# A change to a kernel

A Trainium2 kernel in Tile. Each change is traced through the code before it is run; then its result is given, and at the end why.

## The inputs

From the reference program:

~~~python
kernel_name = 'mk_adj_preln_d2_adj_512_86c548'
def setup_inputs(seed: int = 0):
    np.random.seed(seed)
    _w = jnp.asarray
    def _rec_inputs():
        import jax
        import jax.numpy as jnp
        _gk = jax.random.key(seed)
        x = -0.0003929 + 0.9999 * jax.random.normal(jax.random.fold_in(_gk, 1), (32, 512, 512), jnp.float32)
        _w = (1.0 + jnp.arange(512, dtype=jnp.float32)) ** -0.5
        _w = _w / _w.mean()
        _pij = jnp.clip(0.0078125 * _w[:, None] * _w[None, :], 0.0, 1.0)
        _a = jax.random.uniform(jax.random.fold_in(_gk, 2), (512, 512)) < _pij
        _a = jnp.logical_or(_a, jnp.eye(512, dtype=bool))
        _af = _a.astype(jnp.float32)
        _af = _af * jax.random.uniform(jax.random.fold_in(_gk, 3), (512, 512), jnp.float32, 0.05, 1)
        adj = _af
        return x, adj
    x, adj = _rec_inputs()
    def _L0_gnn_setup():
        import jax, jax.numpy as jnp
        import numpy as np
        B, N, D, O = (8, 4096, 512, 512)
        key = jax.random.key(seed)
        k1, k2, k3, k4 = jax.random.split(key, 4)
        x = jax.random.normal(k1, (B, N, D), dtype=jnp.float32)
        adj = jax.random.uniform(k2, (N, N), dtype=jnp.float32)
        weight = jax.random.normal(k3, (D, O), dtype=jnp.float32) * 0.02
        bias = jax.random.normal(k4, (O,), dtype=jnp.float32) * 0.02
        return {'x': x, 'adj': adj, 'weight': weight, 'bias': bias}
    _L0_gnn_all = _L0_gnn_setup()
    _L0_gnn_in = {k: v for k, v in _L0_gnn_all.items() if k in ('weight', 'bias', )}
    del _L0_gnn_all
    def _L1_gnn_setup():
        import jax, jax.numpy as jnp
        import numpy as np
        B, N, D, H = (4, 2048, 512, 8)
        HD = D // H
        key = jax.random.key(seed)
        ks = jax.random.split(key, 10)
        x = jax.random.normal(ks[0], (B, N, D), dtype=jnp.float32)
        adj = (jax.random.uniform(ks[1], (N, N)) < 0.1).astype(jnp.float32)
        s = 1.0 / np.sqrt(D)
        Wq = jax.random.normal(ks[2], (D, D), dtype=jnp.float32) * s
        Wk = jax.random.normal(ks[3], (D, D), dtype=jnp.float32) * s
        Wv = jax.random.normal(ks[4], (D, D), dtype=jnp.float32) * s
        Wo = jax.random.normal(ks[5], (D, D), dtype=jnp.float32) * s
        bq = jnp.zeros((D,), jnp.float32)
        bk = jnp.zeros((D,), jnp.float32)
        bv = jnp.zeros((D,), jnp.float32)
        bo = jnp.zeros((D,), jnp.float32)
        return {'x': x, 'adj': adj, 'Wq': Wq, 'bq': bq, 'Wk': Wk, 'bk': bk, 'Wv': Wv, 'bv': bv, 'Wo': Wo, 'bo': bo}
    _L1_gnn_all = _L1_gnn_setup()
    _L1_gnn_in = {k: v for k, v in _L1_gnn_all.items() if k in ('Wq', 'bq', 'Wk', 'bk', 'Wv', 'bv', 'Wo', 'bo', )}
    del _L1_gnn_all
    return {
        "x": x,
        "adj": adj,
        "L0_gnn_weight": _L0_gnn_in["weight"],
        "L0_gnn_bias": _L0_gnn_in["bias"],
        "L1_gnn_Wq": _L1_gnn_in["Wq"],
        "L1_gnn_bq": _L1_gnn_in["bq"],
        "L1_gnn_Wk": _L1_gnn_in["Wk"],
        "L1_gnn_bk": _L1_gnn_in["bk"],
        "L1_gnn_Wv": _L1_gnn_in["Wv"],
        "L1_gnn_bv": _L1_gnn_in["bv"],
        "L1_gnn_Wo": _L1_gnn_in["Wo"],
        "L1_gnn_bo": _L1_gnn_in["bo"],
    }
~~~

## The kernel

This version passes the check below.

~~~python
from contextlib import ExitStack
import concourse.bass as bass
import concourse.tile as tile
from concourse import mybir
from concourse.masks import make_identity
from concourse._compat import with_exitstack
F32 = mybir.dt.float32
I32 = mybir.dt.int32
U32 = mybir.dt.uint32
AF = mybir.ActivationFunctionType
ALU = mybir.AluOpType
AX = mybir.AxisListType
PSUM = bass.MemoryType.PSUM
DRAM = bass.MemoryType.DRAM
P = 128
HD = 64
EPS = 1e-5
NEG = 1e9
@with_exitstack
def gnn_two_layers(ctx: ExitStack, tc: tile.TileContext, x, adj, w0, b0, wq, bq, wk, bk, wv, bv, wo, bo, out):
    nc = tc.nc
    B, N, D = x.shape
    C = N // P
    DC = D // P
    keep = ctx.enter_context(tc.tile_pool(name="keep", bufs=1))
    idx = keep.tile([P, C, 8], U32, name="idx")
    flag = keep.tile([1, 1], I32, name="flag")
    adjT = keep.tile([P, C, N], F32, name="adjT")
    ident = keep.tile([P, P], F32, name="ident")
    ones = keep.tile([P, P], F32, name="ones")
    make_identity(nc, ident)
    nc.gpsimd.memset(ones, 1.0)
    with ExitStack() as tmp:
        look = tmp.enter_context(tc.tile_pool(name="look", bufs=1))
        ps_l = tmp.enter_context(tc.tile_pool(name="ps_l", bufs=2, space=PSUM))
        mask = look.tile([P, C, N], F32, name="mask")
        nc.sync.dma_start(mask, adj.rearrange("(c p) m -> p c m", p=P))
        sums = look.tile([P, 4], F32, name="sums")
        for i, (w, v) in enumerate([(wq, bq), (wk, bk)]):
            t = look.tile([P, DC, D], F32, name="wt", bufs=2)
            nc.scalar.dma_start(t, w.rearrange("(c p) o -> p c o", p=P))
            nc.scalar.activation(t, t, AF.Square, accum_out=sums[:, 2 * i:2 * i + 1])
            t = look.tile([P, DC], F32, name="bt", bufs=2)
            nc.gpsimd.dma_start(t, v.rearrange("(c p) -> p c", p=P))
            nc.scalar.activation(t, t, AF.Square, accum_out=sums[:, 2 * i + 1:2 * i + 2])
        for m in range(C):
            pt = ps_l.tile([P, C, P], F32, name="pt")
            for c in range(C):
                nc.tensor.transpose(pt[:, c, :], mask[:, c, m * P:(m + 1) * P], ident)
            nc.scalar.copy(adjT[:, m, :], pt.rearrange("p c q -> p (c q)"))
        top = look.tile([P, C, 8], F32, name="top")
        for c in range(C):
            nc.vector.tensor_scalar(mask[:, c, :], mask[:, c, :], 1.0, NEG, op0=ALU.subtract, op1=ALU.mult)
            nc.vector.max(top[:, c, :], mask[:, c, :])
            nc.vector.max_index(idx[:, c, :], top[:, c, :], mask[:, c, :])
        total = ps_l.tile([P, 4], F32, name="total", bufs=1)
        nc.tensor.matmul(total, ones, sums, start=True, stop=True)
        need = look.tile([P, 1], F32, name="need")
        nc.vector.tensor_reduce(need, total, AX.X, ALU.add)
        nc.vector.tensor_scalar(need, need, 130.0, 1000.0, op0=ALU.mult, op1=ALU.add)
        gap = look.tile([P, C], F32, name="gap")
        nc.vector.tensor_sub(gap, top[:, :, 0], top[:, :, 1])
        least = look.tile([P, 1], F32, name="least")
        nc.vector.tensor_reduce(least, gap, AX.X, ALU.min)
        sure = look.tile([P, 1], F32, name="sure")
        nc.vector.tensor_tensor(sure, least, need, ALU.is_gt)
        count = ps_l.tile([1, 1], F32, name="count", bufs=1)
        nc.tensor.matmul(count, sure, ones[:, 0:1], start=True, stop=True)
        nc.vector.tensor_copy(flag, count)
    single = nc.values_load(flag[0:1, 0:1])
    with tc.If(single > P - 1) as cmp:
        single_path(tc, x, w0, b0, wv, bv, wo, bo, out, adjT, idx, ident, ones)
    with cmp.Else():
        general_path(tc, x, adj, w0, b0, wq, bq, wk, bk, wv, bv, wo, bo, out, adjT, ident)
@with_exitstack
def single_path(ctx: ExitStack, tc: tile.TileContext, x, w0, b0, wv, bv, wo, bo, out, adjT, idx, ident, ones):
    nc = tc.nc
    B, N, D = x.shape
    C, DC = N // P, D // P
    consts = ctx.enter_context(tc.tile_pool(name="consts", bufs=1))
    xpool = ctx.enter_context(tc.tile_pool(name="xpool", bufs=5 * C))
    work = ctx.enter_context(tc.tile_pool(name="work", bufs=2))
    small = ctx.enter_context(tc.tile_pool(name="small", bufs=4))
    ps_m = ctx.enter_context(tc.tile_pool(name="ps_m", bufs=5, space=PSUM))
    ps_t = ctx.enter_context(tc.tile_pool(name="ps_t", bufs=3, space=PSUM))
    dram = ctx.enter_context(tc.tile_pool(name="dram", bufs=3, space=DRAM))
    X, H0, YT, H1, Z = {}, {}, {}, {}, {}
    def load_x(b):
        for c in range(C):
            X[b, c] = xpool.tile([P, D], F32, name="x")
            nc.sync.dma_start(X[b, c], x[b, c * P:(c + 1) * P, :])
    load_x(0)
    w0_s = consts.tile([P, DC, D], F32, name="w0_s")
    nc.sync.dma_start(w0_s, w0.rearrange("(c p) o -> p c o", p=P))
    b0_r = consts.tile([P, D], F32, name="b0_r")
    nc.gpsimd.dma_start(b0_r, bass.AP(tensor=b0.tensor, offset=b0.offset, ap=[[0, P], [1, D]]))
    load_x(1)
    mhalf = consts.tile([P, C], F32, name="mhalf")
    nc.gpsimd.memset(mhalf, -0.5)
    wvo = consts.tile([P, DC, D], F32, name="wvo")
    cvo = consts.tile([P, D], F32, name="cvo")
    def fold_weights():
        with ExitStack() as tmp:
            fold = tmp.enter_context(tc.tile_pool(name="fold", bufs=1))
            wv_s = fold.tile([P, DC, D], F32, name="wv_s")
            nc.scalar.dma_start(wv_s, wv.rearrange("(c p) o -> p c o", p=P))
            wo_s = fold.tile([P, DC, D], F32, name="wo_s")
            nc.scalar.dma_start(wo_s, wo.rearrange("(c p) o -> p c o", p=P))
            bv_c = fold.tile([P, DC], F32, name="bv_c")
            nc.gpsimd.dma_start(bv_c, bv.rearrange("(c p) -> p c", p=P))
            nc.gpsimd.dma_start(cvo, bass.AP(tensor=bo.tensor, offset=bo.offset, ap=[[0, P], [1, D]]))
            wvT = fold.tile([P, DC, D], F32, name="wvT")
            for j in range(DC):
                pt = ps_t.tile([P, DC, P], F32, name="pt")
                for i in range(DC):
                    nc.tensor.transpose(pt[:, i, :], wv_s[:, i, j * P:(j + 1) * P], ident)
                nc.scalar.copy(wvT[:, j, :], pt.rearrange("p c q -> p (c q)"))
            for i in range(DC):
                ps = ps_m.tile([P, D], F32, name="mm")
                for j in range(DC):
                    nc.tensor.matmul(ps, wvT[:, j, i * P:(i + 1) * P], wo_s[:, j, :], start=(j == 0), stop=(j == DC - 1))
                nc.scalar.copy(wvo[:, i, :], ps)
            part = fold.tile([P, D], F32, name="part")
            nc.vector.tensor_scalar_mul(part, wo_s[:, 0, :], bv_c[:, 0:1])
            for j in range(1, DC):
                nc.vector.scalar_tensor_tensor(part, wo_s[:, j, :], bv_c[:, j:j + 1], part, op0=ALU.mult, op1=ALU.add)
            ps = ps_m.tile([P, D], F32, name="mm")
            nc.tensor.matmul(ps, ones, part, start=True, stop=True)
            nc.vector.tensor_add(cvo, ps, cvo)
    def norm_relu(b, dst):
        mv = small.tile([P, C, nc.vector.BN_AGGR_DIM], F32, name="mv")
        for c in range(C):
            st = small.tile([P, nc.vector.BN_STATS_DIM], F32, name="st")
            nc.vector.bn_stats(st, X[b, c])
            nc.vector.bn_aggr(mv[:, c, :], st)
        ve = small.tile([P, C], F32, name="ve")
        nc.vector.tensor_scalar_add(ve, mv[:, :, 1], EPS)
        rstd = small.tile([P, C], F32, name="rstd")
        nc.gpsimd.tensor_tensor(rstd, ve, mhalf, ALU.pow)
        off = small.tile([P, C], F32, name="off")
        nc.vector.scalar_tensor_tensor(off, mv[:, :, 0], -1.0, rstd, op0=ALU.mult, op1=ALU.mult)
        for c in range(C):
            nc.scalar.activation(dst[:, c, :], X[b, c], AF.Relu, bias=off[:, c:c + 1], scale=rstd[:, c:c + 1])
    def ln0(b):
        H0[b] = work.tile([P, C, D], F32, name="h0")
        norm_relu(b, H0[b])
        for c in range(C):
            nc.gpsimd.tensor_add(X[b, c], X[b, c], b0_r)
    def aggregate(b):
        YT[b] = work.tile([P, DC, N], F32, name="yT")
        for d in range(DC):
            ps = ps_m.tile([P, N], F32, name="mm")
            for m in range(C):
                nc.tensor.matmul(ps, H0[b][:, m, d * P:(d + 1) * P], adjT[:, m, :], start=(m == 0), stop=(m == C - 1))
            nc.scalar.copy(YT[b][:, d, :], ps)
    def layer0(b):
        for c in range(C):
            ps = ps_m.tile([P, D], F32, name="mm")
            for d in range(DC):
                nc.tensor.matmul(ps, YT[b][:, d, c * P:(c + 1) * P], w0_s[:, d, :], start=(d == 0), stop=(d == DC - 1))
            nc.vector.tensor_add(X[b, c], ps, X[b, c])
        H1[b] = work.tile([P, C, D], F32, name="h1")
        norm_relu(b, H1[b])
    def layer1(b):
        h1T = work.tile([P, DC, N], F32, name="h1T")
        Z[b] = dram.tile([N, D], F32, name="z")
        for c in range(C):
            pt = ps_t.tile([P, DC, P], F32, name="pt")
            for d in range(DC):
                nc.tensor.transpose(pt[:, d, :], H1[b][:, c, d * P:(d + 1) * P], ident)
            nc.vector.tensor_copy(h1T[:, :, c * P:(c + 1) * P], pt)
        for c in range(C):
            ps = ps_m.tile([P, D], F32, name="mm")
            for d in range(DC):
                nc.tensor.matmul(ps, h1T[:, d, c * P:(c + 1) * P], wvo[:, d, :], start=(d == 0), stop=(d == DC - 1))
            zs = work.tile([P, D], F32, name="zs", bufs=C)
            nc.vector.tensor_add(zs, ps, cvo)
            nc.scalar.dma_start(Z[b][c * P:(c + 1) * P, :], zs)
        for c in range(C):
            nc.gpsimd.indirect_dma_start(
                out=X[b, c], out_offset=None, in_=Z[b],
                in_offset=bass.IndirectOffsetOnAxis(ap=idx[:, c, 0:1], axis=0), compute_op=ALU.add)
            nc.sync.dma_start(out[b, c * P:(c + 1) * P, :], X[b, c])
    ln0(0)
    aggregate(0)
    if B > 1:
        ln0(1)
    for b in range(B):
        if b + 2 < B:
            load_x(b + 2)
        layer0(b)
        if b == 0:
            fold_weights()
        if b + 1 < B:
            aggregate(b + 1)
        if b + 2 < B:
            ln0(b + 2)
        layer1(b)
@with_exitstack
def general_path(ctx: ExitStack, tc: tile.TileContext, x, adj, w0, b0, wq, bq, wk, bk, wv, bv, wo, bo, out, adjT, ident):
    nc = tc.nc
    B, N, D = x.shape
    H = D // HD
    C = N // P
    DC = D // P
    assert N == 512 and D == 512 and DC == H // 2
    consts = ctx.enter_context(tc.tile_pool(name="consts", bufs=1))
    xpool = ctx.enter_context(tc.tile_pool(name="xpool", bufs=3 * C))
    work = ctx.enter_context(tc.tile_pool(name="work", bufs=2))
    small = ctx.enter_context(tc.tile_pool(name="small", bufs=5))
    ps_s = ctx.enter_context(tc.tile_pool(name="ps_s", bufs=4, space=PSUM))
    ps_t = ctx.enter_context(tc.tile_pool(name="ps_t", bufs=2, space=PSUM))
    ps_m = ctx.enter_context(tc.tile_pool(name="ps_m", bufs=2, space=PSUM))
    X = {}
    def load_x(b):
        for c in range(C):
            X[b, c] = xpool.tile([P, D], F32, name="x")
            nc.sync.dma_start(X[b, c], x[b, c * P:(c + 1) * P, :])
    def load_w(w, name):
        t = consts.tile([P, DC, D], F32, name=name)
        nc.sync.dma_start(t, w.rearrange("(c p) o -> p c o", p=P))
        return t
    def load_row(v, name):
        t = consts.tile([P, D], F32, name=name)
        nc.gpsimd.dma_start(t, bass.AP(tensor=v.tensor, offset=v.offset, ap=[[0, P], [1, D]]))
        return t
    def load_col(v, name):
        t = consts.tile([P, DC], F32, name=name)
        nc.gpsimd.dma_start(t, v.rearrange("(c p) -> p c", p=P))
        return t
    load_x(0)
    mask = consts.tile([P, C, N], F32, name="mask")
    nc.scalar.dma_start(mask, adj.rearrange("(c p) m -> p c m", p=P))
    b0_r = load_row(b0, "b0_r")
    w0_s = load_w(w0, "w0_s")
    wq_s, bq_c = load_w(wq, "wq_s"), load_col(bq, "bq_c")
    wk_s, bk_c = load_w(wk, "wk_s"), load_col(bk, "bk_c")
    wv_s, bv_r = load_w(wv, "wv_s"), load_row(bv, "bv_r")
    wo_s, bo_r = load_w(wo, "wo_s"), load_row(bo, "bo_r")
    mhalf = consts.tile([P, 1], F32, name="mhalf")
    nc.gpsimd.memset(mhalf, -0.5)
    for c in range(C):
        nc.vector.tensor_scalar(mask[:, c, :], mask[:, c, :], 1.0, NEG, op0=ALU.subtract, op1=ALU.mult)
    def norm_relu(src, dst):
        st = small.tile([P, nc.vector.BN_STATS_DIM], F32, name="st")
        nc.vector.bn_stats(st, src)
        mv = small.tile([P, nc.vector.BN_AGGR_DIM], F32, name="mv")
        nc.vector.bn_aggr(mv, st)
        ve = small.tile([P, 1], F32, name="ve")
        nc.vector.tensor_scalar_add(ve, mv[:, 1:2], EPS)
        rstd = small.tile([P, 1], F32, name="rstd")
        nc.gpsimd.tensor_tensor(rstd, ve, mhalf, ALU.pow)
        nc.vector.tensor_scalar(dst, src, mv[:, 0:1], 0.0, op0=ALU.subtract, op1=ALU.max)
        nc.scalar.activation(dst, dst, AF.Copy, scale=rstd)
    H0, YT, H1, H1T, Q, K, V, OT = {}, {}, {}, {}, {}, {}, {}, {}
    def ln0(b, c):
        if c == 0:
            H0[b] = work.tile([P, C, D], F32, name="h0", bufs=1)
        norm_relu(X[b, c], H0[b][:, c, :])
        nc.gpsimd.tensor_add(X[b, c], X[b, c], b0_r)
    def aggregate(b, d):
        if d == 0:
            YT[b] = work.tile([P, DC, N], F32, name="yT", tag="yh", bufs=1)
        ps = ps_m.tile([P, N], F32, name="mm")
        for m in range(C):
            nc.tensor.matmul(ps, H0[b][:, m, d * P:(d + 1) * P], adjT[:, m, :], start=(m == 0), stop=(m == C - 1))
        nc.scalar.copy(YT[b][:, d, :], ps)
    def layer0(b, c):
        ps = ps_m.tile([P, D], F32, name="mm")
        for d in range(DC):
            nc.tensor.matmul(ps, YT[b][:, d, c * P:(c + 1) * P], w0_s[:, d, :], start=(d == 0), stop=(d == DC - 1))
        nc.vector.tensor_add(X[b, c], ps, X[b, c])
        H1[b, c] = work.tile([P, D], F32, name="h1", bufs=C)
        norm_relu(X[b, c], H1[b, c])
        nc.gpsimd.tensor_add(X[b, c], X[b, c], bo_r)
    def transpose_h(b, c):
        if c == 0:
            H1T[b] = work.tile([P, DC, N], F32, name="h1T", tag="yh", bufs=1)
        pt = ps_t.tile([P, DC, P], F32, name="pt")
        for d in range(DC):
            nc.tensor.transpose(pt[:, d, :], H1[b, c][:, d * P:(d + 1) * P], ident)
        nc.vector.tensor_copy(H1T[b][:, :, c * P:(c + 1) * P], pt)
    def query(b, o):
        if o == 0:
            Q[b] = work.tile([P, DC, N], F32, name="q")
        ps = ps_m.tile([P, N], F32, name="mm")
        for d in range(DC):
            nc.tensor.matmul(ps, wq_s[:, d, o * P:(o + 1) * P], H1T[b][:, d, :], start=(d == 0), stop=(d == DC - 1))
        nc.vector.tensor_scalar(Q[b][:, o, :], ps, bq_c[:, o:o + 1], HD ** -0.5, op0=ALU.add, op1=ALU.mult)
    def key(b, o):
        if o == 0:
            K[b] = work.tile([P, DC, N], F32, name="k")
        ps = ps_m.tile([P, N], F32, name="mm")
        for d in range(DC):
            nc.tensor.matmul(ps, wk_s[:, d, o * P:(o + 1) * P], H1T[b][:, d, :], start=(d == 0), stop=(d == DC - 1))
        nc.scalar.activation(K[b][:, o, :], ps, AF.Identity, bias=bk_c[:, o:o + 1])
    def value(b, c):
        if c == 0:
            V[b] = work.tile([P, C, D], F32, name="v")
        ps = ps_m.tile([P, D], F32, name="mm")
        for d in range(DC):
            nc.tensor.matmul(ps, H1T[b][:, d, c * P:(c + 1) * P], wv_s[:, d, :], start=(d == 0), stop=(d == DC - 1))
        nc.vector.tensor_add(V[b][:, c, :], ps, bv_r)
    E, PT = {}, {}
    STEPS = C * H // 4
    TILES = [(0, 0), (0, 1), (1, 0), (1, 1)]
    def where(g):
        b, r = divmod(g, STEPS)
        p, r = divmod(r, C // 2)
        return b, p, 2 * r
    def scores(g):
        b, p, c0 = where(g)
        tiles = []
        for dc, s in TILES:
            c, rows = c0 + dc, slice(s * HD, (s + 1) * HD)
            ps = ps_s.tile([P, N], F32, name="s")
            nc.tensor.matmul(ps, Q[b][rows, p, c * P:(c + 1) * P], K[b][rows, p, :], start=True, stop=True)
            tiles.append(ps)
        for (dc, s), ps in zip(TILES, tiles):
            e = work.tile([P, N], F32, name="e", bufs=7)
            nc.vector.tensor_add(e, ps, mask[:, c0 + dc, :])
            nmax = small.tile([P, 1], F32, name="nmax")
            nc.vector.tensor_reduce(nmax, e, AX.X, ALU.max, negate=True)
            rs = small.tile([P, 1], F32, name="rs")
            nc.scalar.activation(e, e, AF.Exp, bias=nmax, accum_out=rs)
            ri = small.tile([P, 1], F32, name="ri")
            nc.vector.reciprocal(ri, rs)
            nc.vector.tensor_scalar_mul(e, e, ri)
            E[g, dc, s] = e
    def transpose_p(g, dc, s):
        b, p, c0 = where(g)
        c = c0 + dc
        if c == 0:
            PT[b, p, s] = work.tile([P, C, N], F32, name="pT", bufs=3)
        e = E.pop((g, dc, s))
        pt = ps_t.tile([P, C, P], F32, name="pt")
        for k in range(C):
            nc.tensor.transpose(pt[:, k, :], e[:, k * P:(k + 1) * P], ident)
        nc.scalar.copy(PT[b, p, s][:, :, c * P:(c + 1) * P], pt)
    def attend(b, p):
        if p == 0:
            OT[b] = work.tile([P, DC, N], F32, name="oT", bufs=1)
        ps = ps_m.tile([P, N], F32, name="mm")
        for k in range(C):
            for s in range(2):
                h = 2 * p + s
                nc.tensor.matmul(ps[s * HD:(s + 1) * HD, :], V[b][:, k, h * HD:(h + 1) * HD], PT[b, p, s][:, k, :],
                                 start=(k == 0), stop=(k == C - 1))
        nc.scalar.copy(OT[b][:, p, :], ps)
    def project(b, c):
        ps = ps_m.tile([P, D], F32, name="mm")
        for d in range(DC):
            nc.tensor.matmul(ps, OT[b][:, d, c * P:(c + 1) * P], wo_s[:, d, :], start=(d == 0), stop=(d == DC - 1))
        nc.vector.tensor_add(X[b, c], ps, X[b, c])
        nc.sync.dma_start(out[b, c * P:(c + 1) * P, :], X[b, c])
    plan = {}
    def at(first, piece, ahead, n=4):
        for i in range(n):
            plan.setdefault(divmod(first + i, 4), []).append((piece, ahead, i))
    at(0, aggregate, 1)
    at(4, project, -1)
    at(8, lambda b, i: load_x(b), 2, n=1)
    at(8, layer0, 1)
    at(14, transpose_h, 1)
    at(18, query, 1)
    at(22, key, 1)
    at(26, value, 1)
    at(20, ln0, 2)
    for c in range(C):
        ln0(0, c)
    if B > 1:
        load_x(1)
    for piece in (aggregate, layer0, transpose_h, query, key, value):
        for i in range(4):
            piece(0, i)
    if B > 1:
        for c in range(C):
            ln0(1, c)
    for g in range(B * STEPS + STEPS):
        b, r = divmod(g, STEPS)
        if b < B:
            scores(g)
        for slot, tile_ in enumerate(TILES):
            done = g - 1
            if 0 <= done < B * STEPS:
                transpose_p(done, *tile_)
            for piece, ahead, i in plan.get((r, slot), ()):
                if (b < B and 0 <= b + ahead < B) or (b == B and ahead == -1):
                    piece(b + ahead, i)
        done = g - 1
        if 0 <= done < B * STEPS and done % (C // 2) == C // 2 - 1:
            attend(*where(done)[:2])
_INS = ["x", "adj", "L0_gnn_weight", "L0_gnn_bias", "L1_gnn_Wq", "L1_gnn_bq", "L1_gnn_Wk", "L1_gnn_bk",
        "L1_gnn_Wv", "L1_gnn_bv", "L1_gnn_Wo", "L1_gnn_bo"]
_OUTS = [((32, 512, 512), "float32")]
def kernel(**inputs):
    import numpy as _np
    import concourse.bacc as _bacc
    import concourse.tile as _tile
    from concourse import mybir as _mybir
    from concourse.bass_utils import run_bass_kernel_spmd as _run
    nc = _bacc.Bacc("TRN2", target_bir_lowering=False, num_devices=1)
    arrays, args = {}, []
    for name in _INS:
        a = _np.ascontiguousarray(inputs[name])
        arrays[f"in_{name}_dram"] = a
        args.append(nc.dram_tensor(f"in_{name}_dram", a.shape, _mybir.dt.from_np(a.dtype), kind="ExternalInput").ap())
    for i, (shape, dtype) in enumerate(_OUTS):
        dt = _mybir.dt.from_np(_np.dtype(dtype))
        args.append(nc.dram_tensor(f"out_{i}_dram", shape, dt, kind="ExternalOutput").ap())
    with _tile.TileContext(nc) as tc:
        gnn_two_layers(tc, *args)
    r = _run(nc, [arrays], core_ids=[0])
    got = tuple(r.results[0][f"out_{i}_dram"] for i in range(len(_OUTS)))
    return got[0]
~~~

## The check

Each version is built for the chip and then run in the instruction-level simulator with its race detector on. The run must end, and the outputs must be finite and agree with the reference within bounds. A version can fail by a data race, a semaphore race, a deadlock, NaN or inf, wrong values, a read of memory that it has not written, or a refusal by the build. The simulator fills memory that was never written with NaN and refuses most reads of bytes that still belong to an earlier tile. Tile gives a tile its slot at its first write; tiles of one tag take their slots in the order in which the code first writes them, while other ready work may be reordered; a deadlock over slots is found when the kernel is built.

## Change 1, to the kernel above

~~~diff
--- before.py
+++ after.py
@@ -77,18 +77,81 @@
     nc = tc.nc
     B, N, D = x.shape
     C, DC = N // P, D // P
+    HALF = N // 2
     consts = ctx.enter_context(tc.tile_pool(name="consts", bufs=1))
-    xpool = ctx.enter_context(tc.tile_pool(name="xpool", bufs=5 * C))
-    work = ctx.enter_context(tc.tile_pool(name="work", bufs=2))
+    xpool = ctx.enter_context(tc.tile_pool(name="xpool", bufs=4))
+    work = ctx.enter_context(tc.tile_pool(name="work", bufs=1))
     small = ctx.enter_context(tc.tile_pool(name="small", bufs=4))
-    ps_m = ctx.enter_context(tc.tile_pool(name="ps_m", bufs=5, space=PSUM))
-    ps_t = ctx.enter_context(tc.tile_pool(name="ps_t", bufs=3, space=PSUM))
+    ps_m = ctx.enter_context(tc.tile_pool(name="ps_m", bufs=6, space=PSUM))
+    ps_t = ctx.enter_context(tc.tile_pool(name="ps_t", bufs=2, space=PSUM))
     dram = ctx.enter_context(tc.tile_pool(name="dram", bufs=3, space=DRAM))
-    X, H0, YT, H1, Z = {}, {}, {}, {}, {}
+    X, H0, H0S, YT, YTS, H1, H1T, H1TS, Z = {}, {}, {}, {}, {}, {}, {}, {}, {}
     def load_x(b):
-        for c in range(C):
-            X[b, c] = xpool.tile([P, D], F32, name="x")
-            nc.sync.dma_start(X[b, c], x[b, c * P:(c + 1) * P, :])
+        X[b] = xpool.tile([P, C, D], F32, name="x")
+        for c in range(C):
+            nc.sync.dma_start(X[b][:, c, :], x[b, c * P:(c + 1) * P, :])
+    def blk(t, chunks, cols):
+        return t[:, 2 * chunks:2 * chunks + 2, cols * HALF:(cols + 1) * HALF]
+    def sums_a(eng, t, name, bufs=1):
+        s = work.tile([P, 4, 2, HALF], F32, name=name, bufs=bufs)
+        a11, a12, a21, a22 = blk(t, 0, 0), blk(t, 1, 0), blk(t, 0, 1), blk(t, 1, 1)
+        eng.tensor_add(s[:, 0], a21, a22)
+        eng.tensor_sub(s[:, 1], s[:, 0], a11)
+        eng.tensor_sub(s[:, 2], a11, a21)
+        eng.tensor_sub(s[:, 3], a12, s[:, 1])
+        return s
+    def sums_b(eng, t, name):
+        s = consts.tile([P, 4, 2, HALF], F32, name=name)
+        b11, b12, b21, b22 = blk(t, 0, 0), blk(t, 0, 1), blk(t, 1, 0), blk(t, 1, 1)
+        eng.tensor_sub(s[:, 0], b12, b11)
+        eng.tensor_sub(s[:, 1], b22, s[:, 0])
+        eng.tensor_sub(s[:, 2], b22, b12)
+        eng.tensor_sub(s[:, 3], b21, s[:, 1])
+        return s
+    def product(a, sa, bt, sb, take):
+        def gemm(bank, lhs, rhs, first):
+            for m in range(2):
+                for k in range(2):
+                    nc.tensor.matmul(bank[:, m, :], lhs[:, k, m * P:(m + 1) * P], rhs[:, k, :],
+                                     start=(first and m == 0 and k == 0), stop=(k == 1), skip_group_check=True)
+        u = ps_m.tile([P, 2, HALF], F32, name="mm")
+        gemm(u, blk(a, 0, 0), blk(bt, 0, 0), True)
+        take("p1", u)
+        yield
+        v = ps_m.tile([P, 2, HALF], F32, name="mm")
+        gemm(v, sa[:, 0], sb[:, 0], True)
+        take("p5", v)
+        yield
+        gemm(u, sa[:, 1], sb[:, 1], False)
+        take("u2", u)
+        yield
+        w = ps_m.tile([P, 2, HALF], F32, name="mm")
+        gemm(w, blk(a, 1, 0), blk(bt, 1, 0), True)
+        take("c11", w)
+        yield
+        gemm(u, sa[:, 2], sb[:, 2], False)
+        take("c22", u)
+        yield
+        gemm(v, sa[:, 3], blk(bt, 1, 1), False)
+        take("c12", v)
+        yield
+        gemm(u, blk(a, 1, 1), sb[:, 3], False)
+        take("c21", u)
+        yield
+    PLACE = {"p1": (0, 0), "p5": (1, 1), "u2": (0, 1), "c11": (0, 0), "c22": (1, 1), "c12": (0, 1), "c21": (1, 0)}
+    def take_new(t):
+        def take(piece, bank):
+            dst = blk(t, *PLACE[piece])
+            if piece in ("c11", "c22", "c12"):
+                nc.vector.tensor_add(dst, bank, dst)
+            else:
+                nc.scalar.copy(dst, bank)
+        return take
+    def take_onto(t):
+        def take(piece, bank):
+            dst = blk(t, *PLACE[piece])
+            nc.vector.tensor_add(dst, bank, dst)
+        return take
     load_x(0)
     w0_s = consts.tile([P, DC, D], F32, name="w0_s")
     nc.sync.dma_start(w0_s, w0.rearrange("(c p) o -> p c o", p=P))
@@ -127,62 +190,64 @@
             ps = ps_m.tile([P, D], F32, name="mm")
             nc.tensor.matmul(ps, ones, part, start=True, stop=True)
             nc.vector.tensor_add(cvo, ps, cvo)
-    def norm_relu(b, dst):
-        mv = small.tile([P, C, nc.vector.BN_AGGR_DIM], F32, name="mv")
-        for c in range(C):
+    def norm_relu(src, dst, chunks):
+        n = len(chunks)
+        mv = small.tile([P, n, nc.vector.BN_AGGR_DIM], F32, name="mv")
+        for i, c in enumerate(chunks):
             st = small.tile([P, nc.vector.BN_STATS_DIM], F32, name="st")
-            nc.vector.bn_stats(st, X[b, c])
-            nc.vector.bn_aggr(mv[:, c, :], st)
-        ve = small.tile([P, C], F32, name="ve")
+            nc.vector.bn_stats(st, src[:, c, :])
+            nc.vector.bn_aggr(mv[:, i, :], st)
+        ve = small.tile([P, n], F32, name="ve")
         nc.vector.tensor_scalar_add(ve, mv[:, :, 1], EPS)
-        rstd = small.tile([P, C], F32, name="rstd")
-        nc.gpsimd.tensor_tensor(rstd, ve, mhalf, ALU.pow)
-        off = small.tile([P, C], F32, name="off")
+        rstd = small.tile([P, n], F32, name="rstd")
+        nc.gpsimd.tensor_tensor(rstd, ve, mhalf[:, 0:n], ALU.pow)
+        off = small.tile([P, n], F32, name="off")
         nc.vector.scalar_tensor_tensor(off, mv[:, :, 0], -1.0, rstd, op0=ALU.mult, op1=ALU.mult)
-        for c in range(C):
-            nc.scalar.activation(dst[:, c, :], X[b, c], AF.Relu, bias=off[:, c:c + 1], scale=rstd[:, c:c + 1])
+        for i, c in enumerate(chunks):
+            nc.scalar.activation(dst[:, c, :], src[:, c, :], AF.Relu, bias=off[:, i:i + 1], scale=rstd[:, i:i + 1])
     def ln0(b):
-        H0[b] = work.tile([P, C, D], F32, name="h0")
-        norm_relu(b, H0[b])
-        for c in range(C):
-            nc.gpsimd.tensor_add(X[b, c], X[b, c], b0_r)
+        H0[b] = work.tile([P, C, D], F32, name="h0", bufs=2)
+        norm_relu(X[b], H0[b], range(C))
+        for c in range(C):
+            nc.gpsimd.tensor_add(X[b][:, c, :], X[b][:, c, :], b0_r)
+        H0S[b] = sums_a(nc.gpsimd, H0[b], "h0s", bufs=2)
     def aggregate(b):
         YT[b] = work.tile([P, DC, N], F32, name="yT")
-        for d in range(DC):
-            ps = ps_m.tile([P, N], F32, name="mm")
-            for m in range(C):
-                nc.tensor.matmul(ps, H0[b][:, m, d * P:(d + 1) * P], adjT[:, m, :], start=(m == 0), stop=(m == C - 1))
-            nc.scalar.copy(YT[b][:, d, :], ps)
+        yield from product(H0[b], H0S[b], adjT, adjT_s, take_new(YT[b]))
+        YTS[b] = sums_a(nc.vector, YT[b], "yTs")
     def layer0(b):
-        for c in range(C):
-            ps = ps_m.tile([P, D], F32, name="mm")
-            for d in range(DC):
-                nc.tensor.matmul(ps, YT[b][:, d, c * P:(c + 1) * P], w0_s[:, d, :], start=(d == 0), stop=(d == DC - 1))
-            nc.vector.tensor_add(X[b, c], ps, X[b, c])
+        for _ in product(YT[b], YTS[b], w0_s, w0_t, take_onto(X[b])):
+            pass
         H1[b] = work.tile([P, C, D], F32, name="h1")
-        norm_relu(b, H1[b])
-    def layer1(b):
-        h1T = work.tile([P, DC, N], F32, name="h1T")
-        Z[b] = dram.tile([N, D], F32, name="z")
+        norm_relu(X[b], H1[b], [0, 1])
+        norm_relu(X[b], H1[b], [2, 3])
+    def transpose_h(b):
+        H1T[b] = work.tile([P, DC, N], F32, name="h1T")
         for c in range(C):
             pt = ps_t.tile([P, DC, P], F32, name="pt")
             for d in range(DC):
                 nc.tensor.transpose(pt[:, d, :], H1[b][:, c, d * P:(d + 1) * P], ident)
-            nc.vector.tensor_copy(h1T[:, :, c * P:(c + 1) * P], pt)
-        for c in range(C):
-            ps = ps_m.tile([P, D], F32, name="mm")
-            for d in range(DC):
-                nc.tensor.matmul(ps, h1T[:, d, c * P:(c + 1) * P], wvo[:, d, :], start=(d == 0), stop=(d == DC - 1))
-            zs = work.tile([P, D], F32, name="zs", bufs=C)
-            nc.vector.tensor_add(zs, ps, cvo)
-            nc.scalar.dma_start(Z[b][c * P:(c + 1) * P, :], zs)
+            nc.scalar.copy(H1T[b][:, :, c * P:(c + 1) * P], pt)
+        H1TS[b] = sums_a(nc.vector, H1T[b], "h1Ts")
+    def layer1(b):
+        for c in range(C):
+            nc.gpsimd.tensor_add(X[b][:, c, :], X[b][:, c, :], cvo)
+        zs = work.tile([P, C, D], F32, name="zs")
+        for _ in product(H1T[b], H1TS[b], wvo, wvo_t, take_new(zs)):
+            pass
+        Z[b] = dram.tile([N, D], F32, name="z")
+        for c in range(C):
+            nc.scalar.dma_start(Z[b][c * P:(c + 1) * P, :], zs[:, c, :])
         for c in range(C):
             nc.gpsimd.indirect_dma_start(
-                out=X[b, c], out_offset=None, in_=Z[b],
+                out=X[b][:, c, :], out_offset=None, in_=Z[b],
                 in_offset=bass.IndirectOffsetOnAxis(ap=idx[:, c, 0:1], axis=0), compute_op=ALU.add)
-            nc.sync.dma_start(out[b, c * P:(c + 1) * P, :], X[b, c])
+            nc.sync.dma_start(out[b, c * P:(c + 1) * P, :], X[b][:, c, :])
+    adjT_s = sums_b(nc.vector, adjT, "adjT_s")
     ln0(0)
-    aggregate(0)
+    w0_t = sums_b(nc.vector, w0_s, "w0_t")
+    for _ in aggregate(0):
+        pass
     if B > 1:
         ln0(1)
     for b in range(B):
@@ -191,8 +256,13 @@
         layer0(b)
         if b == 0:
             fold_weights()
-        if b + 1 < B:
-            aggregate(b + 1)
+            wvo_t = sums_b(nc.vector, wvo, "wvo_t")
+        ahead = aggregate(b + 1) if b + 1 < B else iter(())
+        for _ in range(4):
+            next(ahead, None)
+        transpose_h(b)
+        for _ in ahead:
+            pass
         if b + 2 < B:
             ln0(b + 2)
         layer1(b)
~~~

### Trace

1. The hunks, in order.
   - Pools: `xpool` goes to 4 bufs, `work` to 1, `ps_m` to 6 and `ps_t` to 2. `X[b]` becomes one `[P, C, D]` tile.
   - New helpers: `blk`, `sums_a`, `sums_b`, `product` (a seven-multiply block product in PSUM tiles u, v, w of tag `mm`), `take_new`, `take_onto`.
   - `norm_relu` takes source and chunk list. `ln0` adds `h0s`, `aggregate` is a generator, and `layer0` uses `product`.
   - `transpose_h` is split out. `layer1` adds `cvo` to X, and `zs` becomes one tile.
   - New constants are `adjT_s`, `w0_t`, `wvo_t`. The main loop pauses `aggregate(b + 1)` after four pieces.

2. Algebra, left side. A stationary operand stores A transposed: chunks are A's columns and free columns are A's rows. So `a12 = blk(t, 1, 0)` and `a21 = blk(t, 0, 1)` are right. `sums_a` gives S1=a21+a22, S2=S1-a11, S3=a11-a21, S4=a12-S2. `sums_b` has `b12 = blk(t, 0, 1)` and gives T1=b12-b11, T2=b22-T1, T3=b22-b12, and b21-T2.

3. Algebra, products.
   - u starts as P1=a11·b11. `sa[:, 1], sb[:, 1]` adds S2·T2, giving U2; S3·T3 gives U3; a22·(b21-T2) gives C21.
   - v starts as P5=S1·T1 and adds S4·b22. w is a12·b21.
   - Required: C11=P1+w, C12=U2+P5+S4·b22, C22=U3+P5, C21=U3+a22(b21-T2).
   - `PLACE` sends p1 and c11 to (0,0), u2 and c12 to (0,1), p5 and c22 to (1,1), c21 to (1,0). Expanding C12: P1+S2T2+S1T1+S4b22. The a21 and a22 terms are a21(b11+b22-b12)+a22(b11+b22-b12)+a21(b12-b11)+a22(b12-b11)-a21·b22-a22·b22 = 0. The remaining terms reduce to a11·b12+a12·b22. The products match.

4. Does each destination get a write before being read? `take_new` copies p1, p5, u2 and c21; it adds c11, c22, c12 onto (0,0), (1,1), (0,1), each already copied earlier. `take_onto` adds everything to X, which is loaded. All four quadrants of YT and `zs` are written before `sums_a` or the DMA reads them.

5. Accumulate bits. `start=(first and m == 0 and k == 0)`: the tile is 2·256·4 = 2048 bytes, one bank. Could m=1, k=0 without start add stale data? The Trainium skill's PSUM page says a first matmul clears the bits of the whole 2 KiB bank over the written quadrants; M is 128, so all four. Columns 256..511 then have clear bits and are overwritten at m=1, k=0. Setting m=0's bits touches only its own columns. Matmuls complete in program order. The later `first=False` gemms find all bits set and add. No second start hits u before its last use.

6. Can the scheduler swap m=1, k=0 ahead of the start matmul? The start matmul is the tile's first write, which gives the slot. Both read the same rhs. Their lhs columns come from the same writes, or for `H1T` from c=0 before c=1, so the start matmul is ready no later. It also comes first in code. No printed line gives the second one an earlier claim.

7. Mid-group reads. `take("p1", u)` on ScalarE is followed by TensorE writing u again. These are overlapping bytes of one tile, so RAW and WAR tracking orders both; the same bank is also serialized between engines. The same page allows a synchronised read of a partial sum. `skip_group_check=True` covers the group bookkeeping after a stop; its definition is not printed.

8. PSUM space: 6 + 2 = 8 banks. `product` holds at most u, v, w; during the four-piece pause only `ps_t` is used. `fold_weights` runs between complete products, on the same tag at equal size.

9. SBUF per partition, in KiB: keep about 9.2. consts: 8 w0_s, 2 b0_r, 8 wvo, 2 cvo, 24 for three sums, about 44. xpool 32. work: h0 16, h0s 16, yT, yTs, h1, h1T, h1Ts, zs 8 each = 80. small about 0.6; fold about 26. The total is near 192, below 208 by more than 5.

10. Slots, by hand.
    - X: at b=0, X0, X1 and X2 are live. At b=2, X4 takes X0's slot, and X0's last access, its out DMA, is in iteration 0.
    - h0: `ln0(2)` follows all of `aggregate(1)`; H0[0] was finished before. h0s is alike.
    - yT, one buf: YT[1] is first written after `layer0(0)` read YT[0]. YTS[1] is written at the generator's end, also after that.
    - h1: layer0(1) writes it after `transpose_h(0)` read it. h1T, h1Ts and zs: next written in iteration 1, after layer1(0)'s readers. Every single-slot wait points backwards in code, so no cycle forms.
    - b=31: `iter(())` with `next(ahead, None)` gives nothing, and `layer0(31)` uses the tiles from iteration 30.

11. Generator drive. Four `next` calls issue p1, p5, u2, c11; `for _ in ahead` resumes c22, c12, c21 and then reaches `YTS[b] = ...`. The first call `for _ in aggregate(0)` also finishes. `wvo_t` is bound at b=0 before `layer1(0)` calls it, and `adjT_s` and `w0_t` before `aggregate(0)` and `layer0(0)`.

12. Do names passed as `name=name` share a slot through variable `s`? `load_w` in the passing build holds five `t` tiles in a bufs=1 pool with distinct names, which would lock if the variable named the tag. The tags are therefore distinct.

13. Operands. GpSimd sums touch only SBUF. VectorE adds `tensor_add(dst, bank, dst)` have one PSUM input, with shape [128,2,256] on all sides. ScalarE writes fp32 to SBUF. Pow uses `mhalf[:, 0:n]` with n 4 or 2, matching `ve`. The `mv` tag takes two sizes, and a tag is sized to its largest.

14. `norm_relu` over [0, 1] then [2, 3]: both come in code after all seven takes on X, and Tile makes each wait for the takes on its own chunks, so each row is complete. Each `rstd[:, i:i + 1]` pairs with its own chunk.

15. Layer 1. Previously z carried `cvo`; now X gets `cvo` once per row and the gather adds z once. The result is the same sum. The GpSimd add, the accumulating gather and the out DMA touch the same X bytes, so Tile orders them by semaphores. X is read by `norm_relu` before `cvo` is added, and WAR holds. The gather reads all of Z[b] after four writes.

16. Precision. Everything is fp32; one level of this scheme adds cancellation of a few ulps of block magnitude. Hub entries in adj make some rows larger, yet errors stay around 1e-5 of scale. The check's bounds are not printed.

17. Weighing: no fault was found. The riskiest access is the accumulation at m=1, k=0 with no start flag, closed by the bank-wide clear from the m=0, k=0 `start`. Remaining doubt lies in builder acceptance of reopened groups and in rounding. The forecast is a pass.

Verdict before the run: it passes the check (chance of passing: 87 in 100).

### Result

The version passed the check. It also gave the right result on a Trainium2 chip.

## Why change 1 passed

A near version read memory that it had not written, or went out of bounds:

~~~text
RuntimeError: Attempt to read data for sbuf tensor cvo_187 (id: 28) accessed memory that's potentially conflicting with
  - wt_83 (line 40, id: 15)
~~~

From that version to this one:

~~~diff
--- before.py
+++ after.py
@@ -222,6 +222,4 @@
         norm_relu(X[b], H1[b], [0, 1])
         norm_relu(X[b], H1[b], [2, 3])
-        for c in range(C):
-            nc.gpsimd.tensor_add(X[b][:, c, :], X[b][:, c, :], cvo)
     def transpose_h(b):
         H1T[b] = work.tile([P, DC, N], F32, name="h1T")
@@ -233,4 +231,6 @@
         H1TS[b] = sums_a(nc.vector, H1T[b], "h1Ts")
     def layer1(b):
+        for c in range(C):
+            nc.gpsimd.tensor_add(X[b][:, c, :], X[b][:, c, :], cvo)
         zs = work.tile([P, C, D], F32, name="zs")
         for _ in product(H1T[b], H1TS[b], wvo, wvo_t, take_new(zs)):
~~~

The easiest break is the order of `cvo`'s first read against its first write. `cvo` is written only inside `fold_weights()`: first by the `nc.gpsimd.dma_start(cvo, ...)` from `bo`, then by `nc.vector.tensor_add(cvo, ps, cvo)`. The loop calls `layer0(b)`, then `fold_weights()` at b = 0, then `layer1(b)`. The near version put `nc.gpsimd.tensor_add(X[b][:, c, :], X[b][:, c, :], cvo)` at the end of `layer0`, so `layer0(0)` read `cvo` before any write. Its message says that a read of `cvo_187` met memory potentially conflicting with `wt_83`, a tile of the `look` pool, which was already closed.

In this version the add opens `layer1`. Both writes of `cvo` precede it in code, so Tile has a write to make it wait on. The deciding rule comes from the code and the message: in unrolled code like this, Tile by itself draws a read's dependency only to a write traced earlier, and without one the simulator refused this read, because the bytes still belonged to an earlier tile. The parent kernel was safe by the same order, since its only later reader, `nc.vector.tensor_add(zs, ps, cvo)`, sat in `layer1`.

The other risk is the group with a single start flag. There the Trainium skill's PSUM page gives the bank-wide clear over the written quadrants. What the near version would return on a chip was not run.

The trace in hindsight. The forecast was right. Steps 3 to 5 carried the arithmetic and the accumulate bits, and they recount correctly. The gap is in coverage. Step 11 checked that `wvo_t`, `adjT_s` and `w0_t` are bound before use but left out `cvo`. Step 15 followed the moved `cvo` add into X without asking who writes `cvo` before `layer1(0)`, which is the very point where the near version failed. Step 7 left the meaning of `skip_group_check=True` open, step 13 stated without a source that a tag is sized to its largest tile, and step 16 guessed the rounding error and had no printed bounds. The result settles that the build accepts these forms and that the error fits the check; the chip run gave the right result too.

To carry over. When the use of a folded constant moves to another stage, find the call that first writes it and confirm that, in the first loop trip, that call stands before the new reader.
